# A change to a kernel

A Trainium2 kernel in raw Bass. Each change is traced through the code before it is run; then its result is given, and at the end why.

## The inputs

From the reference program:

~~~python
kernel_name = 'mk_xattn_seq_d4_seqx_r8_778f7b'
~~~

The reference program's inputs, by name, type and shape:

~~~text
x: float32 [4, 256, 256]
ctx_2048: float32 [4, 256, 256]
mask_BxS2_ik0: int32 [4, 256]
mask_Bx1xSxS2_ff0: float32 [4, 1, 256, 256]
L0_xattn_ln1_scale: float32 [256]
L0_xattn_ln1_offset: float32 [256]
L0_xattn_wq1: float32 [256, 2048]
L0_xattn_bq1: float32 [2048]
L0_xattn_wk1: float32 [256, 2048]
L0_xattn_bk1: float32 [2048]
L0_xattn_wv1: float32 [256, 2048]
L0_xattn_bv1: float32 [2048]
L0_xattn_wo1: float32 [2048, 256]
L0_xattn_bo1: float32 [256]
L0_xattn_bias_k1: float32 [1, 1, 16, 128]
L0_xattn_bias_v1: float32 [1, 1, 16, 128]
L0_xattn_ln2_scale: float32 [256]
L0_xattn_ln2_offset: float32 [256]
L0_xattn_wq2: float32 [256, 2048]
L0_xattn_bq2: float32 [2048]
L0_xattn_wk2: float32 [256, 2048]
L0_xattn_bk2: float32 [2048]
L0_xattn_wv2: float32 [256, 2048]
L0_xattn_bv2: float32 [2048]
L0_xattn_wo2: float32 [2048, 256]
L0_xattn_bo2: float32 [256]
L0_xattn_bias_k2: float32 [1, 1, 16, 128]
L0_xattn_bias_v2: float32 [1, 1, 16, 128]
L0_xattn_ln_mlp_scale: float32 [256]
L0_xattn_ln_mlp_offset: float32 [256]
L0_xattn_w_fc1: float32 [256, 1024]
L0_xattn_b_fc1: float32 [1024]
L0_xattn_w_fc2: float32 [1024, 256]
L0_xattn_b_fc2: float32 [256]
L1_xattn_q_w: float32 [256, 256]
L1_xattn_q_b: float32 [256]
L1_xattn_kv_w: float32 [256, 512]
L1_xattn_kv_b: float32 [512]
L1_xattn_out_w: float32 [256, 256]
L1_xattn_out_b: float32 [256]
L1_xattn_postnorm_w: float32 [256]
L1_xattn_mlp_w1: float32 [256, 1024]
L1_xattn_mlp_b1: float32 [1024]
L1_xattn_mlp_w2: float32 [1024, 256]
L1_xattn_mlp_b2: float32 [256]
L2_xattn_Wq: float32 [256, 256]
L2_xattn_bq: float32 [256]
L2_xattn_Wk: float32 [256, 64]
L2_xattn_bk: float32 [64]
L2_xattn_Wv: float32 [256, 64]
L2_xattn_bv: float32 [64]
L2_xattn_Wo: float32 [256, 256]
L2_xattn_bo: float32 [256]
L2_xattn_gamma: float32 [256]
L2_xattn_beta: float32 [256]
L3_xattn_q_w: float32 [256, 256]
L3_xattn_q_b: float32 [256]
L3_xattn_kv_w: float32 [256, 512]
L3_xattn_kv_b: float32 [512]
L3_xattn_out_w: float32 [256, 256]
L3_xattn_out_b: float32 [256]
L3_xattn_postnorm_w: float32 [256]
L3_xattn_mlp_w1: float32 [256, 1024]
L3_xattn_mlp_b1: float32 [1024]
L3_xattn_mlp_w2: float32 [1024, 256]
L3_xattn_mlp_b2: float32 [256]
~~~

## The kernel

This version passes the check below. Parts that the changes do not touch are left out, as marked.

~~~python
from contextlib import ExitStack
import concourse.bass as bass
from concourse import mybir
P = 128
B = 4
S = 256
D = 256
T = B * S
TT = T // P
KT = D // P
QT = S // P
H0, K0 = 16, 128
E0 = H0 * K0
F = 1024
FT = F // P
# ... lines 16 to 20 left out
AX = mybir.AxisListType
# ... lines 22 to 24 left out
def wait(eng, sem, count):
    if isinstance(count, int) and count <= 0:
        return
    eng.wait_ge(sem, count)
# ... lines 29 to 36 left out
        self.ident = self.sb("ident", [P, P])
        self.cols = self.sb("cols", [P, 2, P])
        self.maskrow = nc.dram_tensor("maskrow", (B, 2 * S), F32).ap()
        self.wq, self.wkv = self.sb("wq", [P, KT, D]), self.sb("wkv", [P, KT, 2 * D])
        self.bv_row = self.sb("bv_row", [P, 2 * D])
    def sb(self, name, shape, dt=F32):
        return self.ctx.enter_context(self.nc.sbuf_tensor(name, shape, dt))
    def stage(self, name, holds_others=False):
        return Stage(self, name, holds_others)
# ... lines 46 to 60 left out
    def clear_used(self, pool):
        for handle in self.used:
            pool.sem_clear(handle)
class Stage:
    def __init__(self, core, name, holds_others):
        self.core, self.name, self.ctx, self.holds_others = core, name, ExitStack(), holds_others
# ... lines 67 to 75 left out
    def sb(self, name, shape, dt=F32):
        return self.ctx.enter_context(self.core.nc.sbuf_tensor(f"{self.name}_{name}", shape, dt))
    def psum(self, name, shape):
        return self.ctx.enter_context(self.core.nc.psum_tensor(f"{self.name}_{name}", shape, F32))
    def sem(self, name):
        self.sems.append(self.core.nc.alloc_semaphore(name=f"{self.name}_{name}"))
        return self.sems[-1]
    def slot_sems(self, name, count):
        return [self.sem(f"{name}{n}") for n in range(count)]
# ... lines 85 to 95 left out
        at = 0
        for name, count in group:
# ... lines 98 to 100 left out
PLACES = column_places()
def columns(core, name):
    n, at, count = PLACES[name]
# ... lines 104 to 108 left out
        rows = st.sb("rows", [P, 2, P])
        mask_i = st.sb("mask_i", [B, S], I32)
        mask_f = st.sb("mask_f", [B, 2 * S], F32R)
        turned = st.psum("turned", [P, 4, 512])
        turned_cols = st.psum("turned_cols", [P, 2, P])
        ctx_in, rows_in, x_in = st.sem("ctx_in"), st.sem("rows_in"), st.sem("x_in")
# ... lines 115 to 120 left out
            def _(sp):
                sp.dma_start(c_tok[:], ins["ctx_2048"].rearrange("b (t p) d -> p (b t) d", p=P)).then_inc(ctx_in, 16)
                sp.dma_start(mask_i[:], ins["mask_BxS2_ik0"]).then_inc(ctx_in, 16)
                sp.dma_start(core.x[:], ins["x"].rearrange("b (t p) d -> p (b t) d", p=P)).then_inc(x_in, 16)
                sp.wait_ge(masked, 2)
                sp.dma_start(core.maskrow, mask_f[:].bitcast(F32)).then_inc(mask_out, 16)
                sp.wait_ge(mask_out, 16)
                sp.wait_ge(x_in, 16)
# ... lines 129 to 146 left out
            def _(pool):
                core.clear_used(pool)
                nc.gpsimd.memset(rows[:], 0.0).then_inc(rows_zeroed, 1)
                nc.gpsimd.memset(core.ident[:], 0.0).then_inc(zeroed, 1)
                pool.wait_ge(zeroed, 1)
                nc.gpsimd.affine_select(out=core.ident[:], in_=core.ident[:], compare_op=ALU.not_equal, fill=1.0,
                                        base=0, pattern=[[-1, P]], channel_multiplier=1).then_inc(ident_made, 1)
# ... lines 154 to 188 left out
def turn(core, name, src, norm=None, eps=0.0, scale=None, offset=None, factor=1.0, ahead=None):
    nc, ident = core.nc, core.ident
# ... lines 191 to 199 left out
        turned = st.psum("turned", [P, 4, 512])
# ... lines 201 to 203 left out
        z = type("Semaphores", (), {n: st.sem(n) for n in ("w_in0", "w_in1", "rows_in", "one_set", "split",
                                                           "hi_split", "chunk_out", "chunk_hi")})
# ... lines 206 to 209 left out
                def _(sp):
                    ahead.prepare_sync(sp, z)
                @block.scalar
                def _(act):
                    ahead.prepare_scalar(act, z)
                    act.wait_ge(sc_done, 1 if offset is None else 2)
                    for n, (kt, cols) in enumerate(chunks):
                        act.wait_ge(tile_turned, n + 1)
                        bias = 0.0 if offset is None else sc[:, KT + kt:KT + kt + 1]
                        nc.scalar.activation(core.xT[:, kt, cols], turned[:, n, :], ACT.Identity, bias=bias,
                                             scale=sc[:, kt:kt + 1]).then_inc(z.chunk_out, 1)
            @block.gpsimd
            def _(pool):
                core.clear_used(pool)
                if norm:
                    nc.gpsimd.memset(power[:], -0.5).then_inc(power_set, 1)
                    pool.wait_ge(power_set, 1)
                    pool.wait_ge(base_done, 1)
                    nc.gpsimd.tensor_tensor(out=rstd[:], in0=base[:], in1=power[:], op=ALU.pow).then_inc(rstd_done, 1)
                if ahead is not None:
                    ahead.prepare_pool(pool, z, 0)
                    ahead.prepare_pool(pool, z, 1)
# ... lines 232 to 276 left out
            def _(pe):
                for half in range(2):
                    if norm:
                        pe.wait_ge(normed_done, 4 * half + 4)
                    for kt in range(KT):
                        for i in range(4):
                            t = 4 * half + i
                            tile = normed[:, t, kt * P:(kt + 1) * P] if norm else src[:, t, kt * P:(kt + 1) * P]
                            mm = nc.tensor.transpose(turned[:, KT * half + kt, i * P:(i + 1) * P], tile, ident[:])
                        mm.then_inc(tile_turned, 1)
def steps(text):
    return [(w[0], int(w[1])) for w in text.split()]
# ... lines 289 to 294 left out
NK = S + 1
NKP = NK + 1
# ... lines 297 to 324 left out
        self.core, self.i = core, i
# ... lines 326 to 329 left out
        self.one = st.sb("one", [P, 1])
# ... lines 331 to 351 left out
        for row, src in ((self.vbias, "bias_v"), (self.bv_row, "bv"), (self.bo_row, "bo")):
# ... lines 353 to 373 left out
def cross_attention0(core, i, w):
# ... lines 375 to 377 left out
    with core.stage(f"a{i}") as st:
# ... lines 379 to 381 left out
        q_hi, q_lo = st.sb("q_hi", [P, 2, T], F32R), st.sb("q_lo", [P, 2, T], F32R)
        k_hi, k_lo = st.sb("k_hi", [P, 2, B, NKP], F32R), st.sb("k_lo", [P, 2, B, NKP], F32R)
        v_sum = st.sb("v_sum", [P, 2, 512])
        v_hi, v_lo = [st.sb(n, [P, 2, TT, PW], F32R) for n in ("v_hi", "v_lo")]
        negmax, den, rden = st.sb("negmax", [P, 2, QT]), st.sb("den", [P, 2, QT]), st.sb("rden", [P, 2, QT])
# ... lines 387 to 393 left out
        g_ps, s_ps = st.psum("g_ps", [P, 2, 512]), st.psum("s_ps", [P, 2, QT, 512])
        t_ps, o_ps = st.psum("t_ps", [P, 512]), st.psum("o_ps", [P, 512])
# ... lines 396 to 399 left out
        z = type("Semaphores", (), {n: st.sem(n) for n in sems})
# ... lines 401 to 412 left out
        with nc.Block() as block:
# ... lines 414 to 499 left out
            def _(act):
# ... lines 501 to 511 left out
                def step(kind, n, p, s, h):
# ... lines 513 to 532 left out
                def body(p, vs):
                    for s, h, more, after in halves(p):
                        for kind, n in ACT_STEPS[s]:
                            if not left_out(kind, n, s, more, after):
                                step(kind, n, p, s, h)
                pairs(act, body)
            @block.vector
            def _(dve):
# ... lines 541 to 567 left out
                def values(number, bank, p, vs, j):
                    dve.wait_ge(z.pair_set, p + 1)
                    dve.wait_ge(z.turn_done, number + 1)
                    wait(dve, z.v_split, 8 * p + 2 * j - 2)
                    nc.vector.tensor_tensor(v_sum[:, j % 2].rearrange("p (t d) -> p t d", d=PW),
                                            g_ps[:, bank].rearrange("p (t d) -> p t d", d=PW),
                                            vb[:].rearrange("p (o d) -> p o d", o=1).broadcast_to([P, 2, PW]),
                        ALU.add).then_inc(z.turn_out, 1)
                def step(kind, n, p, s, h, vs):
# ... lines 577 to 624 left out
                def body(p, vs):
                    for s, h, more, after in halves(p):
                        if more:
                            set_head(h + 1, 1 - s)
                            dve.wait_ge(z.head_set, h + 2)
                        if s == 0 and after:
                            set_pair(p + 1)
                        for kind, n in DVE_STEPS[s]:
                            if not left_out(kind, n, s, more, after):
                                step(kind, n, p, s, h, vs)
                pairs(dve, body)
            @block.tensor
            def _(pe):
# ... lines 638 to 645 left out
                def group(number, bank, h, s, g):
# ... lines 647 to 650 left out
                    src = ((h_hi, h_lo), (c_hi, c_lo))[n]
# ... lines 652 to 655 left out
                def values(number, bank, p, j):
                    take_turn(number)
                    wait(pe, z.wv_split, 2 * p)
                    for tj in range(2):
                        tok = slice((2 * j + tj) * P, (2 * j + tj + 1) * P)
                        for kt in range(KT):
                            mm = product(g_ps[:, bank, tj * PW:(tj + 1) * PW], (c_hi[:, kt, tok], c_lo[:, kt, tok]),
                                         (w.wv_hi[:, kt], w.wv_lo[:, kt]), kt == 0, kt == KT - 1)
                    mm.then_inc(z.turn_done, 1)
                def step(kind, n, p, s, h, vs):
# ... lines 666 to 682 left out
                    elif kind == "T":
                        pe.wait_ge(z.norm_done, 2 * (u + 1))
                        wait(pe, z.t_out, u)
                        for kt in range(QT):
                            for qt in range(QT):
                                at = (kt * QT + qt) * P
# ... lines 689 to 716 left out
                def body(p, vs):
                    for s, h, more, after in halves(p):
                        for kind, n in PE_STEPS[s]:
                            if not left_out(kind, n, s, more, after):
                                step(kind, n, p, s, h, vs)
                pairs(pe, body)
class MlpBuffers:
    def __init__(self, st, core, w1):
        self.core, self.w1 = core, w1
# ... lines 726 to 728 left out
    def prepare_sync(self, sp, z):
        for half in range(2):
            src = self.core.ins[self.w1][:, half * (F // 2):(half + 1) * (F // 2)].rearrange("(t p) f -> p t f", p=P)
            sp.dma_start(self.w1_raw[:, half], src).then_inc((z.w_in0, z.w_in1)[half], 16)
    def prepare_scalar(self, act, z):
        for half in range(2):
# ... lines 735 to 742 left out
def mlp(core, name, w, b1, w2, b2, gelu, next_layer=None, out=None):
    nc, ins = core.nc, core.ins
    with core.stage(name) as st:
# ... lines 746 to 750 left out
        w2_in, b2_in, w2_hi_done, w2_lo_done, h_done, h_out, hi_done, lo_done, y_done, y_out, x_ready, stored = [
            st.sem(n) for n in ("w2_in", "b2_in", "w2_hi_done", "w2_lo_done", "h_done", "h_out", "hi_done", "lo_done",
                                "y_done", "y_out", "x_ready", "stored")]
        next_in = st.sem("next_in")
# ... lines 755 to 757 left out
        with nc.Block() as block:
            @block.gpsimd
            def _(pool):
                core.clear_used(pool)
                for q in range(4):
                    part = slice(q * FT // 4, (q + 1) * FT // 4)
                    pool.wait_ge(w2_hi_done, q + 1)
                    nc.gpsimd.tensor_tensor(w2_lo[:, part], w2_raw[:, part], w2_hi[:, part].bitcast(F32), ALU.subtract
                                            ).then_inc(w2_lo_done, 1)
            @block.sync
            def _(sp):
                sp.dma_start(w2_raw[:], ins[w2].rearrange("(t p) d -> p t d", p=P)).then_inc(w2_in, 16)
                sp.dma_start(b2_row[:], ins[b2].rearrange("(o n) -> o n", o=1).broadcast_to([P, D])).then_inc(b2_in, 16)
                if next_layer:
                    sp.wait_ge(next_in, core.load_projections(sp, next_layer, next_in))
                if out is not None:
                    dst = out.rearrange("b (t p) d -> p (b t) d", p=P)
                    for t in range(0, TT, 2):
                        sp.wait_ge(y_out, t + 2)
                        sp.dma_start(dst[:, t:t + 2], core.x[:, t:t + 2]).then_inc(stored, 16)
                    sp.wait_ge(stored, 8 * TT)
            @block.tensor
            def _(pe):
# ... lines 781 to 785 left out
                for n in range(2 * FT):
# ... lines 787 to 789 left out
                    fh, at = f // (FT // 2), f % (FT // 2) * P
# ... lines 791 to 807 left out
            def _(act):
                for n in range(2 * FT):
                    half, f = n // FT, n % FT
                    act.wait_ge(h_done, n + 1)
                    wait(act, lo_done, n - 3)
                    nc.scalar.activation(hid[:, n % 4], h_ps[:, n % 4], gelu, bias=columns(core, b1)[:, f:f + 1]
                                         ).then_inc(h_out, 1)
                    if 2 <= n < 6:
                        part = slice((n - 2) * FT // 4, (n - 1) * FT // 4)
                        act.wait_ge(w2_in, 16)
                        nc.scalar.activation(w2_hi[:, part], w2_raw[:, part], ACT.Copy).then_inc(w2_hi_done, 1)
            @block.vector
            def _(dve):
# ... lines 821 to 835 left out
                for t in range(TT):
                    dve.wait_ge(y_done, t + 1)
                    dve.wait_ge(x_ready, t + 1)
                    nc.vector.tensor_tensor(core.x[:, t], y_ps[:, t % 4, 0:D], core.x[:, t], ALU.add).then_inc(y_out, 1)
def norm_and_mlp(core, layer, src, w1, b1, w2, b2, gelu, next_layer=None, out=None, **norm):
    with core.stage(f"w{layer}", holds_others=True) as st:
        w = MlpBuffers(st, core, w1)
        turn(core, f"r{layer}", src, ahead=w, **norm)
        mlp(core, f"m{layer}", w, b1, w2, b2, gelu, next_layer, out)
U = 4
class Small:
    def __init__(self, layer):
        self.layer, self.grouped = layer, layer == 2
        self.HD = 8 if self.grouped else 16
        self.NQ = 8 if self.grouped else 4
        self.quads = B * self.NQ
        self.kheads = 1 if self.grouped else 4
        self.NK = S if self.grouped else 2 * S
        self.NKT = self.NK // P
        self.W = 4 * self.HD
# ... lines 856 to 861 stand in the diff
        sp.dma_start(q_st[n * HD:(n + 1) * HD, s].bitcast(F32),
                     q_stack[part, bass.ds(i * c.W, c.W), :].rearrange("(j d) t -> d j t", d=HD)).then_inc(q_in, 16)
# ... lines 864 to 874 stand in the diff
        KW = 64 if c.grouped else D
        wq, wkv, bv_row = core.wq, core.wkv, core.bv_row
        ones = st.sb("ones", [1, 512])
        n_k = c.NK // S
        KM = 1 if c.grouped else KT
        KP = 64 if c.grouped else P
        q_f, q_hi, q_lo = (st.sb("q_f", [P, KT, T]), st.sb("q_hi", [P, KT, T], F32R), st.sb("q_lo", [P, KT, T], F32R))
        k_f = st.sb("k_f", [KP, KM, B, n_k, S])
        k_hi, k_lo = st.sb("k_hi", [KP, KM, B, n_k, S], F32R), st.sb("k_lo", [KP, KM, B, n_k, S], F32R)
        qk_ps, v_ps = st.psum("qk_ps", [P, 4, 512]), st.psum("v_ps", [P, 4, 512])
        mask_in, qk_done, qk_f, qk_hi, qk_lo, v_done, v_out, stored = [
            st.sem(n) for n in ("mask_in", "qk_done", "qk_f", "qk_hi", "qk_lo", "v_done", "v_out",
                                "stored")]
        ones_set, stacks_zero, v_zero, rows_in, first_in = [
            st.sem(n) for n in ("ones_set", "stacks_zero", "v_zero", "rows_in", "first_in")]
        bq = columns(core, f"L{L}_xattn_bq" if c.grouped else f"L{L}_xattn_q_b")
        bk = columns(core, f"L{L}_xattn_bk" if c.grouped else f"L{L}_kv_b_k")
        if c.grouped:
            k_cols = lambda kt, m: wkv[:, kt, 0:KW]
            v_cols = lambda kt: wkv[:, kt, KW:2 * KW]
            v_bias = bv_row[:, 0:KW]
        else:
            kv = wkv[:].rearrange("p t (n two) -> p t n two", two=2)
            k_cols = lambda kt, m: kv[:, kt, m * P:(m + 1) * P, 0]
            v_cols = lambda kt: kv[:, kt, :, 1]
            v_bias = bv_row[:].rearrange("p (n two) -> p n two", two=2)[:, :, 1]
        groups = [(True, m, src, half) for m in range(KM) for src in range(n_k) for half in range(2)]
        groups += [(False, m, 0, half) for m in range(KT) for half in range(2)]
        tiles = [(src, t) for src in range(n_k) for t in range(TT)]
        def places(part_q, part_k, g):
            is_k, m, src, half = groups[g]
# ... lines 906 to 911 stand in the diff
                        (k_hi, k_lo)[part][:, m].rearrange("p b s t -> p b (s t)"))
            return (q_stack[part].rearrange("(b c) t -> c b t", b=B)[m * P:(m + 1) * P],
                    (q_hi, q_lo)[part][:, m].rearrange("p (b t) -> p b t", b=B))
        with nc.Block() as block:
            @block.gpsimd
            def _(pool):
# ... lines 918 to 925 stand in the diff
            def _(sp):
# ... lines 927 to 958 stand in the diff
                    if g >= 4:
                        pe.wait_ge(qk_f, g - 3)
                    rhs = core.xT if not is_k or src else core.cT
                    for kt in range(KT):
                        lhs = k_cols(kt, m) if is_k else wq[:, kt, m * P:(m + 1) * P]
                        mm = nc.tensor.matmul(qk_ps[0:KP if is_k else P, g % 4], lhs,
                                              rhs[:, kt, half * 512:(half + 1) * 512],
                                              start=(kt == 0), stop=(kt == KT - 1))
                    mm.then_inc(qk_done, 1)
                for n, (src, t) in enumerate(tiles):
                    if n >= 4:
                        pe.wait_ge(v_out, n - 3)
                    lhs = (core.cT, core.xT)[src]
                    for kt in range(KT):
                        mm = nc.tensor.matmul(v_ps[:, n % 4, 0:KW], lhs[:, kt, t * P:(t + 1) * P], v_cols(kt),
# ... lines 974 to 976 left out
            def _(dve):
# ... lines 978 to 993 left out
                nc.vector.tensor_tensor(places(q_lo, k_lo, g), places(q_f, k_f, g),
                                        places(q_hi, k_hi, g).bitcast(F32), ALU.subtract).then_inc(qk_lo, 1)
# ... lines 996 to 1002 left out
            def _(act):
                for g in range(len(groups)):
                    act.wait_ge(qk_f, g + 1)
                    nc.scalar.activation(places(q_hi, k_hi, g), places(q_f, k_f, g), ACT.Copy).then_inc(qk_hi, 1)
def small_attention(core, c, q_stack, k_stack, v_all, o_all, q_st, k_st, v_st, mask):
    nc, L = core.nc, c.layer
    HD, NKT, KH = c.HD, c.NKT, c.kheads
    NM = 8
    NS = 4 if c.grouped else 8
    NE = 2 if c.grouped else 4
    LQ, LK = 3, 3 if c.grouped else 4
    if c.grouped:
        pe_steps, act_steps = steps("S0 E0 M0 S1 P0 S2 P1 S3 E1 X0"), steps("E0 O0 E1")
        dve_steps = steps("S0 M0 S1 S2 S3 X0")
    else:
        pe_steps = steps("S0 E0 S1 M0 P0 S2 P1 S3 E1 S4 P2 S5 E2 S6 P3 S7 E3 X0")
        act_steps, dve_steps = steps("E0 E1 E2 O0 E3"), steps("S0 S1 S2 M0 S3 S4 S5 S6 S7 X0")
    def turned(i):
        return not isinstance(i, int) or 1 <= i <= c.quads
    def iterations(body):
        def flags(i):
            return i < c.quads, 2 <= i <= c.quads + 1, i >= 3
        def run(eng):
            loops = (c.quads - 2 - U) // U
            for i in range(U):
                body(i // U, i, i % U, *flags(i), i + 2 < c.quads)
            with eng.Fori(1, 1 + loops) as r:
                for s in range(U):
                    body(r, U * r + s, s, True, True, True, True)
            for i in range(U * (1 + loops), c.quads + 3):
                body(i // U, i, i % U, *flags(i), i + 2 < c.quads)
        return run
    with core.stage(f"s{L}") as st:
        mx = st.sb("mx", [P, U, NM])
        mxT = st.sb("mxT", [NM, U, P], F32R)
        probT = st.sb("probT", [P, U, NE, 2 * 512])
        oT = st.sb("oT", [P, S])
        rden = st.sb("rden", [P, QT, 4])
        s_ps = st.psum("s_ps", [P, 2, 512])
        st_ps = st.psum("st_ps", [P, 4, 512])
        o_ps, x_ps = st.psum("o_ps", [P, 512]), st.psum("x_ps", [P, 512])
# ... lines 1044 to 1046 left out
        z = type("Semaphores", (), {n: st.sem(n) for n in names})
        q_in, k_in = st.slot_sems("q_in", U), st.slot_sems("k_in", U)
# ... lines 1049 to 1054 left out
        def prob_of(slot, j, kt):
            e, at = (kt, j * S) if c.grouped else (j, kt * S)
            return probT[:, slot, e, at:at + S]
        with nc.Block() as block:
            @block.sync
            def _(sp):
                def load(i, s):
                    wait(sp, z.st_done, NE * (i - 3))
                    load_stacks(core, c, sp, q_stack, k_stack, q_st, k_st, i, s, q_in[s], k_in[s])
                def body(r, i, s, st1, st2, st3, ahead):
                    if turned(i):
                        sp.wait_ge(z.mx_out, i)
                        m, s1 = c.MAX_ROW, (s + 3) % U
                        sp.dma_start(q_st[m:m + 1, s1].bitcast(F32).rearrange("o j (t n) -> o (j t) n", n=P),
                                     mxT[:, s1].bitcast(F32)).then_inc(z.row_in, 16)
                    if ahead:
                        load(i + 2, (s + 2) % U)
                iterations(body)(sp)
            @block.gpsimd
            def _(pool):
                core.clear_used(pool)
                def body(r, i, s, st1, st2, st3, ahead):
                    if st1:
                        if c.grouped:
                            wait(pool, z.max_done, NM * (i - 3))
                            nc.gpsimd.tensor_copy(mask_st[:, s], mask[:, bass.ds((i // c.NQ) * QT, QT)]
                                                  ).then_inc(z.mask_set, 1)
                        wait(pool, z.o_done, i - 3)
                        src = v_all[:, bass.ds(i, 1)].rearrange("p o k (j d) -> p (o k) j d", d=HD)
                        nc.gpsimd.tensor_copy(v_st[:, s, :, :, 0:HD], src).then_inc(z.v_in, 1)
                iterations(body)(pool)
            @block.scalar
            def _(act):
# ... lines 1088 to 1092 left out
                def step(kind, n, i, s, st1, st2, st3):
# ... lines 1094 to 1102 left out
                def body(r, i, s, st1, st2, st3, ahead):
                    for kind, n in act_steps:
                        step(kind, n, i, s, st1, st2, st3)
                iterations(body)(act)
            @block.vector
            def _(dve):
# ... lines 1109 to 1115 left out
                def maxima(n, i, s):
# ... lines 1117 to 1123 left out
                    qt, pair = n % 2, n // 2
# ... lines 1125 to 1127 left out
                    for jj in range(2):
                        m = QT * (2 * pair + jj) + qt
                        nc.vector.tensor_tensor_reduce(
# ... lines 1131 to 1133 left out
                            accum_out=mx[:, s, m:m + 1]).then_inc(z.max_done, 1)
                def outputs(i):
                    dve.wait_ge(z.x_done, i - 2)
                    wait(dve, z.x_out, i - 3)
                    xv = x_ps[:, 0:S].rearrange("p (t j w) -> p t j w", t=QT, j=4)
                    nc.vector.reciprocal(rden[:], xv[:, :, :, HD]).then_inc(z.rden_done, 1)
                    dve.wait_ge(z.rden_done, i - 2)
                    nc.vector.tensor_tensor(
                        o_all[:, :, bass.ds(i - 3, 1)].rearrange("p t g (j d) -> p t (g j) d", d=HD),
                        xv[:, :, :, 0:HD], rden[:].rearrange("p t (j o) -> p t j o", o=1)
                        .broadcast_to([P, QT, 4, HD]), ALU.mult).then_inc(z.x_out, 1)
                def body(r, i, s, st1, st2, st3, ahead):
                    if st1:
                        wait(dve, z.mx_turned, i - 3)
                    for kind, n in dve_steps:
# ... lines 1149 to 1152 left out
                        if kind == "M" and turned(i):
                            dve.wait_ge(z.mx_turned, i)
                            wait(dve, z.row_in, 16 * (i - 3))
                            nc.vector.tensor_scalar(mxT[:, (s + 3) % U], x_ps[0:NM, S:S + P], -1.0, None, ALU.mult
                                                    ).then_inc(z.mx_out, 1)
                iterations(body)(dve)
            @block.tensor
            def _(pe):
                if c.grouped:
                    for b in range(B):
                        for kt in range(NKT):
                            for qt in range(QT):
                                at = kt * S + qt * P
# ... lines 1166 to 1168 left out
                    pe.wait_ge(z.mask_lo, B + 1)
                def scores(n, i, s, r):
                    if n == 0:
                        loads = r if s < 2 else r + 1
                        wait(pe, q_in[s], 16 * LQ * loads)
                        wait(pe, k_in[s], 16 * LK * loads)
                    wait(pe, z.max_done, NM // NS * (NS * i + n - 1))
                    m = c.MAX_ROW
                    if c.grouped:
                        qt, pair = n % 2, n // 2
# ... lines 1179 to 1182 left out
                    else:
                        j, qt = n // 2, n % 2
                        mm = nc.tensor.matmul(s_ps[:, n % 2], q_st[0:m, s, j, qt * P:(qt + 1) * P], k_st[0:m, s, j],
                                              start=True, stop=True)
                    mm.then_inc(z.s_done, 1)
                def shifted(n, i, s):
                    if n == 0:
                        pe.wait_ge(z.row_in, 16 * (i - 1))
                    wait(pe, z.exp_done, NE * (i - 2) + n - 1)
# ... lines 1192 to 1206 left out
                    mm.then_inc(z.st_done, 1)
                def values(kt, i, s):
                    if kt == 0:
                        pe.wait_ge(z.exp_done, NE * (i - 2))
                        pe.wait_ge(z.v_in, i - 2)
                        wait(pe, z.o_out, i - 3)
# ... lines 1213 to 1215 left out
                    if kt == NKT - 1:
                        mm.then_inc(z.o_done, 1)
                def body(r, i, s, st1, st2, st3, ahead):
                    for kind, n in pe_steps:
                        if kind == "S" and st1:
                            scores(n, i, s, r)
                        elif kind == "E" and st2:
                            shifted(n, i, (s + 2) % U)
                        elif kind == "P" and st3:
                            values(n, i, (s + 1) % U)
                        elif kind == "X" and st3:
                            pe.wait_ge(z.o_out, i - 2)
                            wait(pe, z.mx_out, min(i, c.quads) if isinstance(i, int) else i)
                            wait(pe, z.x_out, i - 3)
                            for qt in range(QT):
                                mm = nc.tensor.transpose(x_ps[:, qt * P:(qt + 1) * P], oT[:, qt * P:(qt + 1) * P],
                                                         core.ident[:])
                            mm.then_inc(z.x_done, 1)
                        elif kind == "M" and turned(i):
                            pe.wait_ge(z.max_done, NM * i)
                            wait(pe, z.x_out, i - 3)
                            wait(pe, z.mx_out, i - 1)
# ... lines 1238 to 1243 stand in the diff
        w_sb, b_row = st.sb("w", [P, KT, D]), st.sb("b_row", [P, D])
        t_ps, y_ps = st.psum("t_ps", [P, 4, 512]), st.psum("y_ps", [P, 4, 512])
        w_in, b_in, turned, t_out, x_ready, y_done, y_out = [
            st.sem(n) for n in ("w_in", "b_in", "turned", "t_out", "x_ready", "y_done", "y_out")]
        per = P // c.W
        with nc.Block() as block:
            @block.gpsimd
            def _(pool):
                core.clear_used(pool)
            @block.sync
            def _(sp):
                sp.dma_start(w_sb[:], ins[wo].rearrange("(t p) n -> p t n", p=P)).then_inc(w_in, 16)
                sp.dma_start(b_row[:], ins[bo].rearrange("(o n) -> o n", o=1).broadcast_to([P, D])).then_inc(b_in, 16)
            @block.tensor
            def _(pe):
                for half in range(2):
                    for kt in range(KT):
                        for n in range(4):
                            b, qt = 2 * half + n // QT, n % QT
# ... lines 1263 to 1265 left out
                        mm.then_inc(turned, 1)
# ... lines 1267 to 1276 left out
            def _(dve):
                for half in range(2):
                    for kt in range(KT):
                        dve.wait_ge(turned, KT * half + kt + 1)
# ... lines 1281 to 1285 left out
                for t in range(TT):
                    dve.wait_ge(y_done, t + 1)
                    dve.wait_ge(x_ready, t + 1)
                    nc.vector.tensor_tensor(dst[:, t], y_ps[:, t % 4, 0:D], dst[:, t], ALU.add).then_inc(y_out, 1)
def final_norm(core, name, gamma, beta, next_layer):
    nc, ins = core.nc, core.ins
    with core.stage(name) as st:
# ... lines 1293 to 1295 left out
        rows_in, stats_done, mv_done, base_done, power_set, rstd_done, x_norm, x_scaled = [
            st.sem(n) for n in ("rows_in", "stats_done", "mv_done", "base_done", "power_set", "rstd_done", "x_norm",
                                "x_scaled")]
        next_in = st.sem("next_in")
        with nc.Block() as block:
            @block.sync
            def _(sp):
                for row, src in ((g_row, gamma), (b_row, beta)):
                    sp.dma_start(row[:], ins[src].rearrange("(o n) -> o n", o=1).broadcast_to([P, D])
                                 ).then_inc(rows_in, 16)
                sp.wait_ge(next_in, core.load_projections(sp, next_layer, next_in))
            @block.gpsimd
            def _(pool):
                core.clear_used(pool)
                nc.gpsimd.memset(power[:], -0.5).then_inc(power_set, 1)
                pool.wait_ge(power_set, 1)
                pool.wait_ge(base_done, 1)
                nc.gpsimd.tensor_tensor(out=rstd[:], in0=base[:], in1=power[:], op=ALU.pow).then_inc(rstd_done, 1)
            @block.vector
            def _(dve):
# ... lines 1316 to 1319 left out
                    nc.vector.bn_aggr(mv[:, t, :], stats[:, t, :]).then_inc(mv_done, 1)
                dve.wait_ge(mv_done, TT)
                nc.vector.tensor_scalar(base[:], mv[:, :, 1], EPS, None, ALU.add).then_inc(base_done, 1)
                dve.wait_ge(rstd_done, 1)
                dve.wait_ge(rows_in, 32)
                for t in range(TT):
                    nc.vector.tensor_scalar(core.x[:, t], core.x[:, t], mv[:, t, 0:1], rstd[:, t:t + 1], ALU.subtract,
                                            ALU.mult).then_inc(x_norm, 1)
                for t in range(TT):
                    dve.wait_ge(x_norm, t + 1)
                    nc.vector.tensor_tensor(core.x[:, t], core.x[:, t], g_row[:], ALU.mult).then_inc(x_scaled, 1)
                for t in range(TT):
                    dve.wait_ge(x_scaled, t + 1)
                    nc.vector.tensor_tensor(core.x[:, t], core.x[:, t], b_row[:], ALU.add)
def small_layer(core, layer, wo, bo, out=None):
    nc = core.nc
# ... lines 1336 to 1354 stand in the diff
        else:
            name = f"L{layer}_xattn_%s"
            norm_and_mlp(core, layer, a_tok, name % "mlp_w1", name % "mlp_b1", name % "mlp_w2", name % "mlp_b2",
                         ACT.Gelu_apprx_tanh, 2 if layer == 1 else None, out, norm="rms", eps=EPS,
                         scale=columns(core, name % "postnorm_w"))
def program(nc, ins, out):
    with ExitStack() as ctx:
        core = Core(nc, ctx, ins)
        with core.stage("c", holds_others=True) as held:
            core.c_hi, core.c_lo = held.sb("c_hi", [P, KT, T], F32R), held.sb("c_lo", [P, KT, T], F32R)
            setup(core)
            for i in (1, 2):
                with core.stage(f"x{i}", holds_others=True) as st:
                    ahead = CrossBuffers(st, core, i)
                    turn(core, f"n0{i}", core.x, norm="ln", eps=LN_EPS0, scale=columns(core, f"L0_xattn_ln{i}_scale"),
                         offset=columns(core, f"L0_xattn_ln{i}_offset"), factor=float(K0) ** -0.5, ahead=ahead)
# ... lines 1371 to 1377 left out
def kernel(**inputs):
# ... lines 1379 to 1383 left out
    for name, value in inputs.items():
        a = np.ascontiguousarray(value)
        arrays[name] = a
        ins[name] = nc.dram_tensor(name, a.shape, mybir.dt.from_np(a.dtype), kind="ExternalInput").ap()
# ... lines 1388 to 1391 left out
~~~

## The check

Each version is built for the chip and then run in the instruction-level simulator with its race detector on. The run must end, and the outputs must be finite and agree with the reference within bounds. A version can fail by a data race, a semaphore race, a deadlock, NaN or inf, wrong values, a read of memory that it has not written, or a refusal by the build. The simulator fills memory that was never written with NaN and refuses most reads of bytes that still belong to an earlier tile.

## Change 1, to the kernel above

~~~diff
--- before.py
+++ after.py
@@ -856,6 +856,14 @@
         self.VW = self.kheads * self.HD
         self.scale = self.HD ** -0.5 if self.grouped else 1.0 / self.HD
         self.MASK_ROW, self.MAX_ROW = 3 * self.HD, P - 1
+        self.HALF = P // 2
+def load_pairs(c, sp, q_stack, k_stack, q_st, k_st, b, s, q_in, k_in):
+    pair = slice(2 * (s % c.NQ), 2 * (s % c.NQ) + 2)
+    for half in range(2):
+        for tile, stack, count, sem in ((q_st, q_stack, c.MASK_ROW + 1, q_in), (k_st, k_stack, c.MASK_ROW + 2, k_in)):
+            rows = slice(half * c.HALF, half * c.HALF + count)
+            sp.dma_start(tile[rows, s].bitcast(F32),
+                         stack[pair, rows, bass.ds(b, 1), :].rearrange("a r o t -> r (a o) t")).then_inc(sem, 16)
 def load_stacks(core, c, sp, q_stack, k_stack, q_st, k_st, i, s, q_in, k_in):
     HD = c.HD
     for n, part in enumerate((0, 0, 1)):
@@ -864,11 +872,6 @@
     for n, part in enumerate((0, 1, 0)):
         sp.dma_start(k_st[n * HD:(n + 1) * HD, s].bitcast(F32),
                      k_stack[part, bass.ds(i * c.VW, c.VW), :].rearrange("(j d) t -> d j t", d=HD)).then_inc(k_in, 16)
-    if not c.grouped:
-        m = c.MASK_ROW
-        sp.dma_start(k_st[m:m + 1, s].bitcast(F32),
-                     core.maskrow[bass.ds(i // c.NQ, 1), :].rearrange("b (o t) -> b o t", o=1)
-                     .broadcast_to([1, c.kheads, c.NK])).then_inc(k_in, 16)
 def small_projections(core, c, q_stack, k_stack, v_all, q_st, k_st, v_st, mask):
     nc, ins, L = core.nc, core.ins, c.layer
     with core.stage(f"p{L}") as st:
@@ -906,6 +909,14 @@
             if is_k:
                 return part_k[:, m, 2 * half:2 * half + 2, src, :]
             return part_q[:, m, half * 512:(half + 1) * 512]
+        def store_pairs(sp, part, is_k, m):
+            stack, tile = (k_stack, (k_hi, k_lo)[part]) if is_k else (q_stack, (q_hi, q_lo)[part])
+            src = tile[:, m].rearrange("p b s t -> p (b s t)") if is_k else tile[:, m]
+            halves = stack.rearrange("g (c r) b t -> (g c) r (b t)", c=2)[8 * m:8 * m + 8]
+            rows = ((0, 2), (1,)) if is_k else ((0, 1), (2,))
+            for n in rows[part]:
+                sp.dma_start(halves[:, n * c.HD:(n + 1) * c.HD, :], src.bitcast(F32)).then_inc(stored, 16)
+            return len(rows[part])
         def store(part, is_k, m):
             if is_k:
                 return (k_stack[part].rearrange("(b c) t -> c b t", b=B)[m * KP:(m + 1) * KP],
@@ -918,8 +929,9 @@
                 core.clear_used(pool)
                 nc.gpsimd.memset(ones[:], 1.0).then_inc(ones_set, 1)
                 nc.gpsimd.memset(v_st[:], 0.0).then_inc(v_zero, 1)
-                nc.gpsimd.memset(q_st[:].bitcast(F32), 0.0).then_inc(stacks_zero, 1)
-                nc.gpsimd.memset(k_st[:].bitcast(F32), 0.0).then_inc(stacks_zero, 1)
+                if c.grouped:
+                    nc.gpsimd.memset(q_st[:].bitcast(F32), 0.0).then_inc(stacks_zero, 1)
+                    nc.gpsimd.memset(k_st[:].bitcast(F32), 0.0).then_inc(stacks_zero, 1)
                 pool.wait_ge(v_zero, 1)
                 nc.gpsimd.memset(v_st[:, :, :, :, c.HD:c.HD + 1], 1.0)
             @block.sync
@@ -927,32 +939,47 @@
                 if c.grouped:
                     sp.dma_start(mask[:], ins["mask_Bx1xSxS2_ff0"].rearrange("b o (t p) k -> p (b o t) k", p=P)
                                  ).then_inc(mask_in, 16)
+                else:
+                    sp.wait_ge(ones_set, 1)
+                    one = ones[:].rearrange("o (a n) -> o a n", a=1)
+                    q_rows = q_stack.rearrange("g (c r) b t -> (g c) r b t", c=2)
+                    k_rows = k_stack.rearrange("g (c r) b t -> (g c) r b t", c=2)
+                    sp.dma_start(q_rows[:, c.MASK_ROW, :, :].rearrange("g (b u) t -> g b (u t)", u=2),
+                                 one.broadcast_to([1, 4 * c.NQ * B // 2, 512])).then_inc(rows_in, 16)
+                    sp.dma_start(k_rows[:, c.MASK_ROW + 1, :, :], one.broadcast_to([1, 4 * c.NQ * B, 512])
+                                 ).then_inc(rows_in, 16)
+                    sp.dma_start(k_rows[:, c.MASK_ROW, :, :].rearrange("g b t -> g (b t)"),
+                                 core.maskrow.rearrange("(o b) t -> o (b t)", o=1).broadcast_to([4 * c.NQ, B * c.NK])
+                                 ).then_inc(rows_in, 16)
                 n = 0
                 for g, (is_k, m, _, _) in enumerate(groups):
                     if g + 1 == len(groups) or groups[g + 1][:2] != (is_k, m):
                         for part in range(2):
                             sp.wait_ge((qk_hi, qk_lo)[part], g + 1)
+                            if not c.grouped:
+                                n += store_pairs(sp, part, is_k, m)
+                                continue
                             dst, src = store(part, is_k, m)
                             sp.dma_start(dst, src.bitcast(F32)).then_inc(stored, 16)
                             n += 1
-                sp.wait_ge(ones_set, 1)
-                sp.wait_ge(stacks_zero, 2)
-                row = ones[:].rearrange("o (a n) -> o a n", a=1)
-                if not c.grouped:
-                    m = c.MASK_ROW
-                    sp.dma_start(q_st[m:m + 1].bitcast(F32).rearrange("o u j t -> o (u j t)").rearrange(
-                        "o (a n) -> o a n", n=512), row.broadcast_to([1, U * 2, 512])).then_inc(rows_in, 16)
-                m = c.MAX_ROW
-                sp.dma_start(k_st[m:m + 1].bitcast(F32).rearrange("o u j t -> o (u j t)").rearrange(
-                    "o (a n) -> o a n", n=256), row[:, :, 0:256].broadcast_to([1, U * c.kheads * c.NK // 256, 256])
-                    ).then_inc(rows_in, 16)
+                if c.grouped:
+                    sp.wait_ge(ones_set, 1)
+                    sp.wait_ge(stacks_zero, 2)
+                    row = ones[:].rearrange("o (a n) -> o a n", a=1)
+                    m = c.MAX_ROW
+                    sp.dma_start(k_st[m:m + 1].bitcast(F32).rearrange("o u j t -> o (u j t)").rearrange(
+                        "o (a n) -> o a n", n=256), row[:, :, 0:256].broadcast_to([1, U * c.kheads * c.NK // 256, 256])
+                        ).then_inc(rows_in, 16)
                 sp.wait_ge(stored, 16 * n)
-                sp.wait_ge(rows_in, 16 if c.grouped else 32)
+                sp.wait_ge(rows_in, 16 if c.grouped else 48)
                 for i in range(2):
-                    load_stacks(core, c, sp, q_stack, k_stack, q_st, k_st, i, i, first_in, first_in)
+                    if c.grouped:
+                        load_stacks(core, c, sp, q_stack, k_stack, q_st, k_st, i, i, first_in, first_in)
+                    else:
+                        load_pairs(c, sp, q_stack, k_stack, q_st, k_st, 0, i, first_in, first_in)
                 if c.grouped:
                     sp.wait_ge(mask_in, 16)
-                sp.wait_ge(first_in, 2 * 16 * (6 if c.grouped else 7))
+                sp.wait_ge(first_in, 2 * 16 * (6 if c.grouped else 4))
             @block.tensor
             def _(pe):
                 for g, (is_k, m, src, half) in enumerate(groups):
@@ -1238,6 +1265,177 @@
                             nc.tensor.transpose(x_ps[0:NM, S:S + P], mx[:, (s + 3) % U], core.ident[:]
                                                 ).then_inc(z.mx_turned, 1)
                 iterations(body)(pe)
+def pair_attention(core, c, q_stack, k_stack, v_all, o_all, q_st, k_st, v_st):
+    nc, L = core.nc, c.layer
+    HD, NKT, HALF = c.HD, c.NKT, c.HALF
+    NS, NM, NE = 4, 8, 8
+    SROWS, EROWS = c.MASK_ROW + 1, c.MASK_ROW + 2
+    pe_steps = steps("S0 E0 E1 P0 P1 S1 E2 E3 P2 P3 M0 S2 E4 E5 S3 E6 E7 X0")
+    act_steps = steps("E0 E1 E2 E3 O0 E4 E5 E6 E7")
+    dve_steps = steps("S0 S1 M0 S2 S3 X0")
+    def turned(i):
+        return not isinstance(i, int) or 1 <= i <= c.quads
+    def iterations(body):
+        def flags(i):
+            return i < c.quads, 2 <= i <= c.quads + 1, i >= 3
+        def run(eng):
+            loops = (c.quads - 2 - U) // U
+            for i in range(U):
+                body(i // U, i, i % U, *flags(i), i + 2 < c.quads)
+            with eng.Fori(1, 1 + loops) as r:
+                for s in range(U):
+                    body(r, U * r + s, s, True, True, True, True)
+            for i in range(U * (1 + loops), c.quads + 3):
+                body(i // U, i, i % U, *flags(i), i + 2 < c.quads)
+        return run
+    with core.stage(f"s{L}") as st:
+        mx = st.sb("mx", [P, U, 2, NS])
+        mxT = st.sb("mxT", [NM, U, P], F32R)
+        probT = st.sb("probT", [P, U, NS, 2 * 512])
+        oT = st.sb("oT", [P, S])
+        rden = st.sb("rden", [P, QT, 4])
+        s_ps = st.psum("s_ps", [P, 4, 512])
+        st_ps = st.psum("st_ps", [P, 2, 512])
+        o_ps, x_ps = st.psum("o_ps", [P, 512]), st.psum("x_ps", [P, 512])
+        names = ("v_in", "s_done", "max_done", "mx_turned", "mx_out", "row_in", "st_done", "exp_done", "o_done",
+                 "o_out", "x_done", "rden_done", "x_out")
+        z = type("Semaphores", (), {n: st.sem(n) for n in names})
+        q_in, k_in = st.slot_sems("q_in", U), st.slot_sems("k_in", U)
+        def rows(tile, half, count, s):
+            return tile[half * HALF:half * HALF + count, s]
+        with nc.Block() as block:
+            @block.sync
+            def _(sp):
+                def load(r, i, s):
+                    wait(sp, z.st_done, NE * (i - 3))
+                    load_pairs(c, sp, q_stack, k_stack, q_st, k_st, r, s, q_in[s], k_in[s])
+                def body(r, i, s, st1, st2, st3, ahead):
+                    if turned(i):
+                        sp.wait_ge(z.mx_out, i)
+                        s1 = (s + 3) % U
+                        for half in range(2):
+                            m = half * HALF + c.MASK_ROW + 1
+                            sp.dma_start(q_st[m:m + 1, s1].bitcast(F32).rearrange("o a (t n) -> o (a t) n", n=P),
+                                         mxT[NS * half:NS * half + NS, s1].bitcast(F32)).then_inc(z.row_in, 16)
+                    if ahead:
+                        load(r + (s + 2) // U, i + 2, (s + 2) % U)
+                iterations(body)(sp)
+            @block.gpsimd
+            def _(pool):
+                core.clear_used(pool)
+                def body(r, i, s, st1, st2, st3, ahead):
+                    if st1:
+                        wait(pool, z.o_done, i - 3)
+                        src = v_all[:, bass.ds(i, 1)].rearrange("p o k (j d) -> p (o k) j d", d=HD)
+                        nc.gpsimd.tensor_copy(v_st[:, s, :, :, 0:HD], src).then_inc(z.v_in, 1)
+                iterations(body)(pool)
+            @block.scalar
+            def _(act):
+                def step(kind, n, i, s, st1, st2, st3):
+                    if kind == "O" and st3:
+                        act.wait_ge(z.o_done, i - 2)
+                        wait(act, z.x_done, i - 3)
+                        nc.scalar.activation(oT[:], o_ps[:, 0:S], ACT.Copy).then_inc(z.o_out, 1)
+                    elif kind == "E" and st2:
+                        act.wait_ge(z.st_done, NE * (i - 2) + n + 1)
+                        half = n % 2
+                        nc.scalar.activation(probT[:, (s + 2) % U, n // 2, half * 512:(half + 1) * 512],
+                                             st_ps[:, half], ACT.Exp).then_inc(z.exp_done, 1)
+                def body(r, i, s, st1, st2, st3, ahead):
+                    for kind, n in act_steps:
+                        step(kind, n, i, s, st1, st2, st3)
+                iterations(body)(act)
+            @block.vector
+            def _(dve):
+                def maxima(n, i, s):
+                    dve.wait_ge(z.s_done, NS * i + n + 1)
+                    nc.vector.tensor_reduce(mx[:, s, :, n], s_ps[:, 2 * (n % 2):2 * (n % 2) + 2], AX.X, ALU.max
+                                            ).then_inc(z.max_done, 1)
+                def outputs(i):
+                    dve.wait_ge(z.x_done, i - 2)
+                    wait(dve, z.x_out, i - 3)
+                    xv = x_ps[:, 0:S].rearrange("p (t j w) -> p t j w", t=QT, j=4)
+                    nc.vector.reciprocal(rden[:], xv[:, :, :, HD]).then_inc(z.rden_done, 1)
+                    dve.wait_ge(z.rden_done, i - 2)
+                    nc.vector.tensor_tensor(
+                        o_all[:, :, bass.ds(i - 3, 1)].rearrange("p t g (j d) -> p t (g j) d", d=HD),
+                        xv[:, :, :, 0:HD], rden[:].rearrange("p t (j o) -> p t j o", o=1)
+                        .broadcast_to([P, QT, 4, HD]), ALU.mult).then_inc(z.x_out, 1)
+                def body(r, i, s, st1, st2, st3, ahead):
+                    if st1:
+                        wait(dve, z.mx_turned, i - 3)
+                    for kind, n in dve_steps:
+                        if kind == "S" and st1:
+                            maxima(n, i, s)
+                        if kind == "X" and st3:
+                            outputs(i)
+                        if kind == "M" and turned(i):
+                            dve.wait_ge(z.mx_turned, i)
+                            wait(dve, z.row_in, 32 * (i - 3))
+                            nc.vector.tensor_scalar(mxT[:, (s + 3) % U], x_ps[0:NM, S:S + P], -1.0, None, ALU.mult
+                                                    ).then_inc(z.mx_out, 1)
+                iterations(body)(dve)
+            @block.tensor
+            def _(pe):
+                def scores(n, i, s, r):
+                    if n == 0:
+                        loads = r if s < 2 else r + 1
+                        wait(pe, q_in[s], 32 * loads)
+                        wait(pe, k_in[s], 32 * loads)
+                    wait(pe, z.max_done, NS * i + n - 1)
+                    a, qt = n // QT, n % QT
+                    for half in range(2):
+                        mm = nc.tensor.matmul(s_ps[:, 2 * (n % 2) + half],
+                                              rows(q_st, half, SROWS, s)[:, a, qt * P:(qt + 1) * P],
+                                              rows(k_st, half, SROWS, s)[:, a], start=True, stop=True)
+                    mm.then_inc(z.s_done, 1)
+                def shifted(n, i, s):
+                    if n == 0:
+                        pe.wait_ge(z.row_in, 32 * (i - 1))
+                    wait(pe, z.exp_done, NE * (i - 2) + n - 1)
+                    a, pair, half = n // 4, n // 2 % 2, n % 2
+                    for k in range(2):
+                        kt = 2 * pair + k
+                        mm = nc.tensor.matmul(st_ps[:, half, k * S:(k + 1) * S],
+                                              rows(k_st, half, EROWS, s)[:, a, kt * P:(kt + 1) * P],
+                                              rows(q_st, half, EROWS, s)[:, a], start=True, stop=True)
+                    mm.then_inc(z.st_done, 1)
+                def values(kt, i, s):
+                    if kt == 0:
+                        pe.wait_ge(z.exp_done, NE * (i - 2))
+                        pe.wait_ge(z.v_in, i - 2)
+                        wait(pe, z.o_out, i - 3)
+                    for j in range(4):
+                        a, half = j // 2, j % 2
+                        at = half * 512 + kt % 2 * S
+                        mm = nc.tensor.matmul(o_ps[32 * j:32 * j + 32, 0:S], v_st[:, s, kt, j],
+                                              probT[:, s, 2 * a + kt // 2, at:at + S], start=(kt == 0),
+                                              stop=(kt == NKT - 1))
+                    if kt == NKT - 1:
+                        mm.then_inc(z.o_done, 1)
+                def body(r, i, s, st1, st2, st3, ahead):
+                    for kind, n in pe_steps:
+                        if kind == "S" and st1:
+                            scores(n, i, s, r)
+                        elif kind == "E" and st2:
+                            shifted(n, i, (s + 2) % U)
+                        elif kind == "P" and st3:
+                            values(n, i, (s + 1) % U)
+                        elif kind == "X" and st3:
+                            pe.wait_ge(z.o_out, i - 2)
+                            wait(pe, z.mx_out, min(i, c.quads) if isinstance(i, int) else i)
+                            wait(pe, z.x_out, i - 3)
+                            for qt in range(QT):
+                                mm = nc.tensor.transpose(x_ps[:, qt * P:(qt + 1) * P], oT[:, qt * P:(qt + 1) * P],
+                                                         core.ident[:])
+                            mm.then_inc(z.x_done, 1)
+                        elif kind == "M" and turned(i):
+                            pe.wait_ge(z.max_done, NS * i)
+                            wait(pe, z.x_out, i - 3)
+                            wait(pe, z.mx_out, i - 1)
+                            nc.tensor.transpose(x_ps[0:NM, S:S + P], mx[:, (s + 3) % U].rearrange("p c n -> p (c n)"),
+                                                core.ident[:]).then_inc(z.mx_turned, 1)
+                iterations(body)(pe)
 def project_out(core, name, c, o_all, wo, bo, dst):
     nc, ins = core.nc, core.ins
     with core.stage(name) as st:
@@ -1336,19 +1534,24 @@
     c = Small(layer)
     turn(core, f"t{layer}", core.x)
     KC = 64 if c.grouped else D
-    q_stack = nc.dram_tensor(f"q_stack{layer}", (2, B * D, S), F32).ap()
-    k_stack = nc.dram_tensor(f"k_stack{layer}", (2, B * KC, c.NK), F32).ap()
+    pairs = 2 * c.NQ
+    q_shape, k_shape = ((2, B * D, S), (2, B * KC, c.NK)) if c.grouped else ((pairs, P, B, S), (pairs, P, B, c.NK))
+    q_stack = nc.dram_tensor(f"q_stack{layer}", q_shape, F32).ap()
+    k_stack = nc.dram_tensor(f"k_stack{layer}", k_shape, F32).ap()
     with core.stage(f"a{layer}", holds_others=True) as outer:
         a_tok = core.x if c.grouped else outer.sb("a_tok", [P, TT, D])
         with core.stage(f"l{layer}", holds_others=True) as st:
             v_all = st.sb("v_all", [P, c.quads, c.NKT, c.VW])
             o_all = st.sb("o_all", [P, QT, c.quads, c.W])
-            q_st = st.sb("q_st", [P, U, 4, S], F32R)
-            k_st = st.sb("k_st", [P, U, c.kheads, c.NK], F32R)
+            q_st = st.sb("q_st", [P, U, 4 if c.grouped else 2, S], F32R)
+            k_st = st.sb("k_st", [P, U, 1 if c.grouped else 2, c.NK], F32R)
             v_st = st.sb("v_st", [P, U, c.NKT, c.kheads, 32])
             mask = st.sb("mask", [P, B * QT, S]) if c.grouped else None
             small_projections(core, c, q_stack, k_stack, v_all, q_st, k_st, v_st, mask)
-            small_attention(core, c, q_stack, k_stack, v_all, o_all, q_st, k_st, v_st, mask)
+            if c.grouped:
+                small_attention(core, c, q_stack, k_stack, v_all, o_all, q_st, k_st, v_st, mask)
+            else:
+                pair_attention(core, c, q_stack, k_stack, v_all, o_all, q_st, k_st, v_st)
             project_out(core, f"o{layer}", c, o_all, wo, bo, a_tok)
         if c.grouped:
             final_norm(core, f"n{layer}", "L2_xattn_gamma", "L2_xattn_beta", 3)
~~~

### Trace

**Step 1. The diff by hunk.**
- `Small` gains `HALF` = 64. `load_pairs` loads q (49 rows) and k (50 rows) at partitions 0 and 64.
- `load_stacks` loses the mask-row DMA.
- `store_pairs` writes the hi/lo parts into `(8, 128, B, t)` DRAM stacks.
- The `q_st` and `k_st` memsets and `stacks_zero` become grouped only.
- The sync block gains three row fills on `rows_in` (48). `stored` counts `n`, and `first_in` waits for 4 DMAs per quad.
- `pair_attention` is new: `s_ps` 4 banks, `st_ps` 2, `o_ps` 1, `x_ps` 1, and new step orders.
- `small_layer` gets new stack shapes, `q_st` and `k_st` with 2 pair slots, and a dispatch on `grouped`.

**Step 2. Stores.** For layers 1 and 3, HD = 16 and there are 16 heads. `store_pairs` takes `[8 * m:8 * m + 8]` of the 16 (pair, half) entries, so head h goes to pair h//2, half h%2. The q blocks are hi, hi, lo; the k blocks are hi, lo, hi. Their product is hi·hi + hi·lo + lo·hi. Destination (8,16,2048) meets source (128,2048): 262144 elements each, in one order. The SBUF side keeps partitions in dim 0. Is unequal rank refused? The passing row DMA already pairs `(1,8,128)` with `(8,128)`, and the Trainium skill's DMA page reports copies whose two sides split their dims differently. That supports legality but does not print the builder's check.

`n` is 3 per (is_k, m), four pairs, so 12; the wait is 192 and it is the total.

**Step 3. Row fills.** q row 48: destination (16,2,512), source (1,32,512), both 16384. k row 49: (16,4,512) against (1,64,512). k row 48: (16,2048) on both sides, from `maskrow` (4,512). `ones` is ordered by `sp.wait_ge(ones_set, 1)`. The rows are disjoint from 0..47. All three are waited for by `rows_in` 48 before any load. DRAM rows 49 (q) and 50..63 stay unwritten; `MASK_ROW + 1` and `MASK_ROW + 2` never read them.

**Step 4. Loads.** Slot s takes pairs 2s and 2s+1, heads 4s..4s+3, and batch b. Quad i = 4b + s, so this matches `v_all` at i. The q source `"a r o t -> r (a o) t"` has shape (49,2,256), with o of size 1. Merging a with a trailing size-1 dim has no printed precedent; mathematically it is one stride of P·B·S. A rearrange that tests strides without exempting size 1 would refuse it. The printed lines do not settle that.

Batch argument `r + (s + 2) // U`: i = 2 gives b = 1, quad 4. In the loop, r = 2 and s = 3 give b = 3, quad 13, slot 1. Tail i = 13 gives b = 3, quad 15. All agree. `first_in`: 2 quads × 4 × 16 = 128, the waited value.

**Step 5. Unwritten memory after the memset removal.** Scores read partitions 0..48 and 64..112, all loaded. Shifted reads 50 rows; q rows 49 and 113 come from the row DMAs at `half * HALF + c.MASK_ROW + 1`, and the k rows come from the load. No operand touches the cleared region that vanished.

**Step 6. Slot reuse and load semaphores.** Each slot load adds 32 to `q_in[s]` and 32 to `k_in[s]`. At i = 2, r = 0 the wait is 32 after one load; at i = 4 slot 0 wants 32. Loading quad i+2 at iteration i waits for `st_done` 8(i-1), the last shifted matmul of quad i-2, the slot's former tenant. At i = 2 that is 8, from E0..E7 of iteration 2, whose only wait on a row DMA is for `row_in` 32 from turn 1. No cycle.

**Step 7. Maximum rows.** `mx[:, s, :, n]` becomes transposed row half·4+n, with n = 2a+qt. `mxT[4·half:4·half+4]` unfolds to (a t) n, the query order. Two DMAs give 32 per turn. Could turn i's increments meet E0's wait of 32(i-1)? Turn i follows `mx_out` i, which follows M0 on the tensor queue, behind E0 in the same iteration. They cannot. DVE's wait for 32(i-3) comes after `mx_turned` i, which is behind that same E0, so those increments have all landed. Quad 15 at i = 17 waits for 512, and turn 16 provides it.

**Step 8. PSUM.** Eight banks in total. `s_ps[:, 2 * (n % 2) + half]` puts half 0 in banks 0 and 2, half 1 in 1 and 3; `st_ps[:, half]` does the same. Does a row tile at 0 share a bank with one at 64? Never. The PSUM page warns of exactly that collision. Score n waits for `max_done` 4i+n-1, so the reduction n-2 is finished. Shifted n waits for `exp_done` 8(i-2)+n-1, so its bank is read. One increment on the last matmul covers the pair, since the tensor page says matmuls complete in program order. The two `start=True` products in `st_ps` use disjoint columns and each is a single product, so cleared bits lose nothing.

**Step 9. Values.** Exp n = 4a+2pair+half writes index n//2 = 2a+pair at half·512. `values` reads `2 * a + kt // 2` at half·512 + (kt%2)·256, the same bytes. P0 waits for `exp_done` 8(i-2), everything up to iteration i-1. The `probT` slot's old reader, quad i-6, finished well before, behind O0's `o_done` waits. The four outputs sit in separate quadrants.

**Step 10. Order across engines.** ACT runs E0..E3, O0, E4; PE issues P3 before E4, so O0's `o_done` i-2 can arrive. P0 wants `o_out` i-3, from the previous iteration. M0 wants `max_done` 4i, `x_out` i-3 and `mx_out` i-1, all of earlier iterations. DVE's M0 sits after S1, and PE's S1 precedes its M0. X waits for `mx_out` up to 16 in the tail and for `x_out` i-3, so DVE is off `x_ps` before the bank is written. i = 18 needs only o and x counts, which reach 16.

**Step 11. Remaining details.** `tensor_reduce` reads (P,2,512) and writes (P,2). Its positional order `AX.X, ALU.max` cannot be confirmed from printed lines. The new Exp has no scale; the old Exp and the scaling of `q_f` are left out, though a mask row and a maximum row inside the product suggest scaling earlier. SBUF falls: `q_st` 16 to 8 KiB, `k_st` 32 to 16 KiB, `probT` stays at 64 KiB. For the grouped layer `LK` 3, `rows_in` 16 and `first_in` 192 still match, with all its memsets kept.

**Step 12. Weighing.** No count, slot or bank fails. The riskiest new access is the row-tiled pair of score matmuls, closed by the bank index `2 * (n % 2) + half` and `max_done` 4i+n-1. What is left is builder doubt over `(a o)`, DMA shapes and argument order, and the unseen scaling. The forecast is a pass, with a build refusal the likeliest alternative.

Verdict before the run: it passes the check (chance of passing: 80 in 100).

### Result

The version passed the check. It also gave the right result on a Trainium2 chip.

## Why change 1 passed

A near version produced NaN or inf:

~~~text
NonfiniteError: q_stack1 has 15360 nan elements, 23.4375%
~~~

From that version to this one:

~~~diff
--- before.py
+++ after.py
@@ -860,8 +860,9 @@
 def load_pairs(c, sp, q_stack, k_stack, q_st, k_st, b, s, q_in, k_in):
     pair = slice(2 * (s % c.NQ), 2 * (s % c.NQ) + 2)
-    sp.dma_start(q_st[:, s].bitcast(F32), q_stack[pair, :, bass.ds(b, 1), :].rearrange("a r o t -> r (a o) t")
-                 ).then_inc(q_in, 16)
-    sp.dma_start(k_st[:, s].bitcast(F32), k_stack[pair, :, bass.ds(b, 1), :].rearrange("a r o t -> r (a o) t")
-                 ).then_inc(k_in, 16)
+    for half in range(2):
+        for tile, stack, count, sem in ((q_st, q_stack, c.MASK_ROW + 1, q_in), (k_st, k_stack, c.MASK_ROW + 2, k_in)):
+            rows = slice(half * c.HALF, half * c.HALF + count)
+            sp.dma_start(tile[rows, s].bitcast(F32),
+                         stack[pair, rows, bass.ds(b, 1), :].rearrange("a r o t -> r (a o) t")).then_inc(sem, 16)
 def load_stacks(core, c, sp, q_stack, k_stack, q_st, k_st, i, s, q_in, k_in):
     HD = c.HD
@@ -979,5 +980,5 @@
                 if c.grouped:
                     sp.wait_ge(mask_in, 16)
-                sp.wait_ge(first_in, 2 * 16 * (6 if c.grouped else 2))
+                sp.wait_ge(first_in, 2 * 16 * (6 if c.grouped else 4))
             @block.tensor
             def _(pe):
@@ -1380,6 +1381,6 @@
                     if n == 0:
                         loads = r if s < 2 else r + 1
-                        wait(pe, q_in[s], 16 * loads)
-                        wait(pe, k_in[s], 16 * loads)
+                        wait(pe, q_in[s], 32 * loads)
+                        wait(pe, k_in[s], 32 * loads)
                     wait(pe, z.max_done, NS * i + n - 1)
                     a, qt = n // QT, n % QT
~~~

The easiest place to break was unwritten DRAM. In each 64-row half of `q_stack` only rows 0 to 48 are written: 48 by `store_pairs` (hi, hi, lo) and row 48 by the `ones` fill. `k_stack` has 50, with the mask row 48 and ones row 49. `load_pairs` takes exactly `c.MASK_ROW + 1` and `c.MASK_ROW + 2` rows per half. q row 49 reaches `q_st` later, from the `mxT` DMA into `half * HALF + c.MASK_ROW + 1`, and `shifted` waits for it with `row_in`. With the memsets now grouped only, nothing else fills the remaining partitions, and no matmul operand (`SROWS`, `EROWS`) reads them.

The near version loaded `q_stack[pair, :, ...]`, all 128 rows. One such read has 128 × 2 × 256 = 65536 elements. Rows 49 to 63 of both halves give 30 × 2 × 256 = 15360, which is 23.4375%, the message's figures exactly. The deciding rule is the check's own: never-written memory holds NaN, and the message shows the DMA read itself being refused, although the matmuls would not have used those rows. Splitting into four DMAs doubles each slot's count, and `32 * loads` and the factor 4 on `first_in` follow it.

The trace in hindsight. Steps 3 and 5 decided it: step 3 lists the unwritten DRAM rows and says the loads never read them, and step 5 covers the partitions. Step 12 ranked the row-tiled score banks as riskiest instead. Step 10 is also wrong that i = 18 "needs only o and x counts": its P0 still waits for `exp_done` 128 and `v_in` 16, and its X for `mx_out` 16, all of which are reached. Another false statement is in step 2: "Destination (8,16,2048) meets source (128,2048): 262144 elements each" holds for k only; for q it is (8,16,1024) against (128,1024), 131072 each. The pass settles the doubts on `(a o)`, the unequal-rank DMAs and the argument order `AX.X, ALU.max`. The scaling in step 11 rested on left-out lines; the right values show it is sound. The other recounted numbers (192, 128, 32 per slot load, 512) hold.

To carry over. When a layout change pads a DRAM tensor and drops the memsets of its SBUF tile, list the rows written in each padded block and compare them with the rows each load and each matmul operand names, since the simulator refuses a DMA read of unwritten rows even if no matmul uses them.
